# A change to a kernel

A Trainium2 kernel in raw Bass. Each change is traced through the code before it is run; then its result is given, and at the end why.

## The inputs

The reference program's inputs, by name, type and shape:

~~~text
L0_attn_x: float32 [4, 256, 256]
L0_attn_Wq: float32 [128, 256]
L0_attn_Wk: float32 [128, 256]
L0_attn_Wv: float32 [256, 256]
L0_attn_Wog: float32 [256, 256]
L0_attn_Wig: float32 [8, 256]
L0_attn_big: float32 [8]
L0_attn_Wfg: float32 [8, 256]
L0_attn_bfg: float32 [8]
L0_attn_gamma: float32 [8, 32]
L0_attn_Wout: float32 [256, 256]
L0_ffn_router_w: float32 [16, 256]
L0_ffn_expert_bias: float32 [16]
L0_ffn_gate_proj: float32 [16, 256, 224]
L0_ffn_up_proj: float32 [16, 256, 224]
L0_ffn_down_proj: float32 [16, 224, 256]
L1_attn_Wq: float32 [128, 256]
L1_attn_Wk: float32 [128, 256]
L1_attn_Wkg1: float32 [16, 256]
L1_attn_Wkg2: float32 [128, 16]
L1_attn_bkg2: float32 [128]
L1_attn_Wv: float32 [256, 256]
L1_attn_Wg: float32 [256, 256]
L1_attn_bg: float32 [256]
L1_attn_Wo: float32 [256, 256]
L1_ffn_gate_weight: float32 [32, 256]
L1_ffn_gate_up_proj: float32 [32, 192, 256]
L1_ffn_down_proj: float32 [32, 256, 96]
L1_ffn_layer_alpha: float32 []
~~~

## The kernel

This version passes the check below. Parts that the changes do not touch are left out, as marked.

~~~python
import itertools
from contextlib import ExitStack
import concourse.bass as bass
from concourse import mybir
ALU = mybir.AluOpType
ACT = mybir.ActivationFunctionType
F32 = mybir.dt.float32
F32R = mybir.dt.float32r
BF16 = mybir.dt.bfloat16
U32 = mybir.dt.uint32
I32 = mybir.dt.int32
AX_X = mybir.AxisListType.X
P = 128
BANK = 512
def build_kernel(nc, a, out):
    B, S, D = a["x"].shape
    T = B * S
    NT = T // P
    KD = D // P
    TB = S // P
    HALF = NT // 2
# ... lines 22 to 34 left out
    E0, I0 = a["gateup0"].shape[0], a["gateup0"].shape[2] // 2
    PAIR, QUAD = 2, 4
    E1, I1 = a["gateup1"].shape[0] * QUAD, a["gateup1"].shape[2] // 2 // QUAD
# ... lines 38 to 41 left out
    with ExitStack() as ctx:
        def sb(name, shape, dt=F32):
            return ctx.enter_context(nc.sbuf_tensor(name, shape, dt))
        def sem(name):
            return ctx.enter_context(nc.semaphore(name))
        PS = ctx.enter_context(nc.psum_tensor("PS", [P, 8, BANK], F32))
        def bank(n):
            return PS[:, n, :]
        TOP0 = 4
        SLOT_TILES = (T * TOP0 - E0) // P + E0
        FEWEST = T * TOP0 // P
        TABLE = 48
        xg = nc.dram_tensor("xg", (E0 * T, D), F32).ap()
        yg = nc.dram_tensor("yg", (SLOT_TILES * P, D), F32).ap()
# ... lines 56 to 66 left out
        bg = sb("bg", [1, D])
        wkg2 = sb("wkg2", [16, P])
        iota_e = sb("iota_e", [P, E1])
        first8 = sb("first8", [P, 8])
        sums = sb("sums", [P, E0 + E1 + NH1])
        wr_sum = sums[:, 0:E0 + E1]
        head_sum = sums[:, E0 + E1:E0 + E1 + NH1]
        block2 = sb("block2", [P, 2, 2 * NH1])
        sel0 = sb("sel0", [P, B * NH0], F32R)
        rep1 = sb("rep1", [P, 8, P], F32R)
        earlier = sb("earlier", [P, P], BF16)
# ... lines 78 to 85 stand in the diff
        XL = sb("XL", [P, KD, T], F32R)
        HTH, HTL = XH, XL
        OGATE = sb("OGATE", [P, NT, D])
        HC = sb("HC", [P, NT, D])
        QT = sb("QT", [P, T])
        LT = QT[0:2 * (E0 + E1), :]
        VXC = NT * NH0 * (DV0 + 1)
        FA_WORDS = KD * T + KD * W0C + VXC + DV0 + 2 * T + KD * D + 2 * BANK
        SQ = sb("SQ", [P, 4, D])
        FA = sb("FA", [P, FA_WORDS])
        at = 0
        def take(n):
            nonlocal at
            at += n
            return FA[:, at - n:at]
# ... lines 101 to 113 left out
        OT = take(KD * T).rearrange("p (k t) -> p k t", k=KD)
        GLA_WORDS = at
        packed_at = FA[:, 0:NT * E0 * TOP0].rearrange("p (t e k) -> p t e k", t=NT, e=E0)
        packed_sum = FA[:, 512:512 + NT * TOP0]
        packed_off = FA[:, 576:576 + E0]
        passed = FA[0:1, 1024:1024 + TABLE * E0].rearrange("p (i e) -> p i e", i=TABLE)
# ... lines 120 to 129 stand in the diff
        MD = 2 * D
        SLOT = 2 * MG + 2 * MD
# ... lines 132 to 141 left out
        W1T = XB[:, :, :].rearrange("p t d -> p (t d)")[:, 0:KD * W1C].rearrange("p (k n) -> p k n", k=KD)
# ... lines 143 to 147 left out
        WRT = sb("WRT", [P, KD, E0 + E1])
        WRC = E0 + E1
        WRS = sb("WRS", [P, KD, 2 * WRC], F32R)
        GI = sb("GI", [P, S])
        GF = sb("GF", [P, S])
        slots_f = GI[:, 0:NT * TOP0]
        ranked = GF[:, 0:HALF * E0 * TOP0].rearrange("p (t e k) -> p t e k", t=HALF, e=E0)
        etiles, elast, efirst = [GI[:, NT * TOP0 + n * E0:NT * TOP0 + (n + 1) * E0] for n in range(3)]
# ... lines 156 to 177 left out
        LG = sb("LG", [P, NT, E1])
        PR = sb("PR", [P, NT, E1])
        picks = PR[:].rearrange("p t e -> p (t e)").bitcast(BF16).rearrange("p (t e k) -> p t e k", t=NT, e=E0)
        EQ = sb("EQ", [P, NT, E1])
        rsum = sb("rsum", [P, NT])
        rbest = sb("rbest", [P, NT])
        top = sb("top", [P, NT, 8])
        tix = sb("tix", [P, NT, 8], U32)
        slots, packed = [tix[:].rearrange("p t k -> p (t k)")[:, c:c + NT * TOP0] for c in (0, NT * TOP0)]
        tif = sb("tif", [P, NT, 8])
        t1 = sb("t1", [P, NT, 8])
# ... lines 189 to 194 stand in the diff
        SIL = sb("SIL", [P, 2, 256])
        WEIGHTS = [WW[:, 0, :], WW[:, 1, :], WW[:, 2, :], SIL[:].rearrange("p a c -> p (a c)")[:, 0:3 * P]]
# ... lines 197 to 242 left out
        dve_chain = sem("dve_chain")
# ... lines 244 to 268 left out
        x_act = sem("x_act")
# ... lines 270 to 272 left out
        rt_exp = sem("rt_exp")
        weights_ready = sem("weights_ready")
# ... lines 275 to 302 left out
        xg_zero = sem("xg_zero")
        mask_ready = sem("mask_ready")
# ... lines 305 to 311 stand in the diff
        gu_split = sem("gu_split")
        sx_tp = sem("sx_tp")
# ... lines 314 to 323 left out
        back_used = sem("back_used")
        stored_to = sem("stored_to")
        yg_zero = sem("yg_zero")
# ... lines 327 to 329 left out
            def link(self, ins):
                ins.then_inc(self.s, 1)
                self.n += 1
                self.eng.wait_ge(self.s, self.n)
# ... lines 334 to 341 left out
        def col(ap, n):
            return ap.unsqueeze(2).broadcast_to([P, ap.shape[1], n])
# ... lines 344 to 346 left out
        def wait_x(eng, n, t):
            before = (n - 1) * (NT // 2)
            if t // 2 % 2:
                eng.wait_ge(x_act, NT + before + 2 * (t // 4) + t % 2 + 1)
            else:
                eng.wait_ge(x_dve, before + 2 * (t // 4) + t % 2 + 1)
        class Moe:
            def __init__(self, n, E, I, pair, parts, chunks, top):
# ... lines 355 to 364 left out
            def part(self, u, j):
# ... lines 366 to 370 left out
            def buffers(self, par):
# ... lines 372 to 378 left out
                else:
                    g = [FA[:, 0:n], RA[:, 0:n], RA[:, n:2 * n]]
                    d = [FA[:, GLA_WORDS:GLA_WORDS + self.dcols], RA[:, 2 * n:2 * n + self.dcols],
                         flat(W1H)[:, 0:self.dcols]]
                return g + d
        MOES = [Moe(0, E0, I0, 1, 1, 2, 4), Moe(1, E1, I1, PAIR, QUAD // PAIR, 3, 8)]
# ... lines 385 to 411 left out
                        fn((pos - lag) % m.body, base + m.total + pos - lag)
        LN_BASE = (0, 2, 2 + NT // 2, 3 + NT // 2)
# ... lines 414 to 419 stand in the diff
        FOLD_COPY_AT, FOLD_AT = 4, 8
        SCALE_AT, SCALED_AT = 3 * NH0, 4 * NH0 - 2
# ... lines 422 to 424 left out
        def _(sp):
            sp.dma_start(XT, a["xT"].rearrange("(k p) t -> p k t", p=P)).then_inc(ld_xt, 16)
            sp.dma_start(W0T, a["w0T"].rearrange("(k p) n -> p k n", p=P)).then_inc(ld_w0, 16)
            consts = [(ident[:], a["ident"]), (identb[:], a["identb"]), (futb[:], a["futb"]),
                      (head_masks[:], a["head_masks"]), (gate_b[:], a["gate_b"]), (gamma[:], a["gamma"]),
                      (bias_r0[:], a["bias_r0"]), (alpha[:], a["alpha"]), (bkg[:], a["bkg"]), (bg[:], a["bg"]),
                      (wkg2[:], a["wkg2T"]), (iota_e[:], a["iota_e"]), (first8[:], a["first8"]),
# ... lines 432 to 439 left out
            def load_expert(m, e, par, free_at):
# ... lines 441 to 444 left out
                sp.dma_start(land_g.rearrange("p (k c) -> p k c", k=KD),
                             gate_up[bass.ds(e, 1)].rearrange("o (k p) i -> p (o k) i", p=P)
                             ).then_inc(ld_exp[par], 16)
                sp.dma_start(land_d.rearrange("p (c d) -> p c d", d=D),
                             src[bass.ds(e, 1)].rearrange("o (c p) d -> p (o c) d", p=m.IP)
# ... lines 450 to 463 left out
        def _(pool):
# ... lines 465 to 475 left out
            ch.link(pool.memset(round_mark[:], 0.0))
# ... lines 477 to 487 left out
            def split_expert(m, par, loaded, free_at, ordinal):
# ... lines 489 to 491 left out
                pool.tensor_tensor(round_mark[:, 0:1], round_mark[:, 1:2], round_mark[:, 2:3], ALU.add)
# ... lines 493 to 506 left out
            pool.tensor_tensor(round_mark[:, 0:1], round_mark[:, 1:2], round_mark[:, 2:3], ALU.add).then_inc(gu_split, 3)
            ch.n += 6
            for t in range(NT):
                pool.wait_ge(hc_ready, t + 1)
                pool.tensor_tensor(OGATE[:, t, :], OGATE[:, t, :], HC[:, t, :], ALU.mult).then_inc(og_ready, 1)
# ... lines 512 to 526 stand in the diff
                g, gh, gl, d, dh, dl = m.slot(e)
                pool.wait_ge(ld_exp[e % 2], loads * (e // 2 + 1))
                pool.wait_ge(sgu_done, free_at)
                pool.tensor_tensor(round_mark[:, 0:1], round_mark[:, 1:2], round_mark[:, 2:3], ALU.add)
# ... lines 531 to 534 left out
                pool.tensor_tensor(round_mark[:, 0:1], round_mark[:, 1:2], round_mark[:, 2:3], ALU.add)
                pool.tensor_scalar(dh, d, 1.0, 0.0, ALU.mult, ALU.add).then_inc(pool_chain, 1)
                pool.wait_ge(pool_chain, chained + 2 * e + 2)
# ... lines 538 to 558 stand in the diff
            pool.wait_ge(q_ready, 4)
            g, gh, gl, d, dh, dl = m.buffers(0)
            done = chained + 2 * EB[1]
# ... lines 562 to 579 left out
            pool.wait_ge(weights_ready, 2)
# ... lines 581 to 586 left out
        def _(act):
# ... lines 588 to 601 left out
            act.dma_start(xg.rearrange("(n p) d -> p n d", p=P),
                          EQ[:].rearrange("p t e -> p (t e)").unsqueeze(1).broadcast_to([P, E0 * NT, D])
                          ).then_inc(xg_zero, 16)
            ch.link(act.activation(GF[:], bank(1)[:, 0:S], ACT.Tanh, bias=gate_bs[:, 1:2], scale=1.0 / CAP))
            ch.link(act.activation(GF[:], GF[:], ACT.Exp, scale=-CAP))
# ... lines 607 to 611 left out
            for t in range(NT):
                act.wait_ge(vo_mm, t + 1)
                act.activation(VX[:, t, :, 0:DV0], bank(6 + t % 2)[:, 0:D].rearrange("p (h v) -> p h v", h=NH0), ACT.Copy)
                act.activation(OGATE[:, t, :], bank(6 + t % 2)[:, D:2 * D], ACT.Sigmoid).then_inc(vo_done, 1)
            act.wait_ge(nl_ready, 1)
            act.activation(NL[:], NL[:], ACT.Exp).then_inc(floor_ready, 1)
# ... lines 618 to 627 left out
            def half_x(f):
                for t in range(f * HALF, (f + 1) * HALF):
                    act.wait_ge(lg_ready, t + 1)
                    act.activation(XB[:, t, :], y_bank(t)[:, 0:D], ACT.Identity, bias=nb[:, t:t + 1],
                                   scale=rstd[:, t:t + 1]).then_inc(x_act, 1)
            def half_rstd(f):
                tiles = slice(f * HALF, (f + 1) * HALF)
                act.wait_ge(ln_var, f + 1)
                act.activation(rstd[:, tiles], rv[:, tiles], ACT.Sqrt).then_inc(ln_rstd, 1)
            for u in range((B + 1) * NH0):
                b, h = u // NH0, u % NH0
                if b < B:
                    act.wait_ge(r_ready, u + 1)
                    if u >= 2:
                        act.wait_ge(w_ready, u - 1)
                    c = 32 * b + HEAD_ORDER[h]
# ... lines 644 to 649 stand in the diff
                if b >= 1 and h == EVAC_AT:
                    act.wait_ge(av_done, b * NH0)
# ... lines 652 to 654 left out
                    if b == B:
                        for p in range(HALF // 2):
                            turned_hi(p)
                        warm(ACT.Sqrt)
                if b >= 1 and h in SQUARE_AT:
                    square((b - 1) * TB + SQUARE_AT.index(h))
            def head_rstd(n, nh, tiles=slice(0, NT)):
# ... lines 662 to 664 left out
                act.activation(hr[:, tiles, 0:nh], hr[:, tiles, 0:nh], ACT.Sqrt).then_inc(rstd_ready, 1)
# ... lines 666 to 670 left out
            def layernorm(n, dst):
# ... lines 672 to 675 left out
                for t in range(NT):
                    if t // 2 % 2:
                        act.activation(dst[:, t, :], bank(4 + t // 2)[:, (t % 2) * D:(t % 2 + 1) * D], ACT.Identity,
                                       bias=nb[:, t:t + 1], scale=rstd[:, t:t + 1]).then_inc(x_act, 1)
                warm(ACT.Exp)
# ... lines 681 to 683 left out
            def router_exp(n, E):
                act.wait_ge(rt_max, n + 1)
                act.activation(PR[:, :, 0:E], LG[:, :, 0:E], ACT.Exp).then_inc(rt_exp, 1)
                warm(ACT.Silu)
            def moe_act(m):
                IP, I = m.IP, m.I
                def silu(pos, u, j):
                    s, q = (pos * m.parts + j) % 2, m.part(u, j)
# ... lines 692 to 700 left out
            room = xg.rearrange("(n p) d -> n p d", p=P)
            rows = {}
            row_regs = [act.alloc_register(f"row{j}") for j in range(ROWS_AT_ONCE)]
            def load_tile(i):
                if i % ROWS_AT_ONCE == 0:
# ... lines 706 to 716 stand in the diff
                I, IP, IC, N = MOES[0].I, MOES[0].IP, MOES[0].IC, SLOT_TILES
                def tokens_hi(i):
                    act.wait_ge(sx_tp, i + 1)
# ... lines 720 to 730 stand in the diff
                for i in range(N + 3):
                    if i + 1 < N:
# ... lines 733 to 751 left out
                    if 0 <= i - 2 < N:
                        v = i - 2
                        act.wait_ge(tiles_done, v + 1)
                        if v >= 4:
                            act.wait_ge(yg_st[v % 4], 16 * (v // 4))
                        act.activation(YO[:, v % 4, :], bank(6 + v % 2)[:, 0:D], ACT.Copy).then_inc(y_evac, 1)
            def layernorm_pairs(dst, hi):
                warm(ACT.Sqrt)
                for p in range(NT // 2):
# ... lines 761 to 763 left out
                    if p % 2:
                        act.wait_ge(ln_bias, LN_BASE[1] + p + 1)
                        for t in (2 * p, 2 * p + 1):
                            act.activation(dst[:, t, :], XB[:, t, :], ACT.Identity, bias=nb[:, t:t + 1],
                                           scale=rstd[:, t:t + 1]).then_inc(x_act, 1)
# ... lines 769 to 772 left out
            head_rstd(0, NH0, slice(HALF, NT))
# ... lines 774 to 776 left out
            for p in range(HALF // 2, NT // 2):
                turned_hi(p)
            half_rstd(1)
# ... lines 780 to 786 stand in the diff
            for hf in range(2):
                act.wait_ge(g_mm, hf + 1)
# ... lines 789 to 795 left out
            for hf in range(2):
                act.wait_ge(kg_abs, hf + 1)
                exps = ch.mark(act.activation(KGL[:, halves[hf]], KGL[:, halves[hf]], ACT.Exp, scale=-1.0))
# ... lines 799 to 804 left out
            for hf in range(2):
                act.wait_ge(kg_log_sigmoid, hf + 1)
                act.activation(DEC[:, halves[hf]], KG[:, halves[hf]], ACT.Exp, scale=1.0 / GATE_NORM
# ... lines 808 to 812 left out
            for p in range(NT // 2):
                act.wait_ge(og_mm, p + 1)
                act.activation(OGATE[:, 2 * p:2 * p + 2, :], bank(6 + p % 2).rearrange("p (t d) -> p t d", t=2),
# ... lines 816 to 823 left out
            layernorm(2, XB)
            hi_parts(3, XH)
            evacuate_logits()
            router_exp(1, E1)
# ... lines 828 to 830 left out
        def _(dve):
            ch = Counter(dve, dve_chain)
            dve.memset(zb[:], 0.0).then_inc(zb_set, 1)
            dve.memset(EQ[:], 0.0).then_inc(zero_set, 1)
# ... lines 835 to 901 left out
            def head_var(n, nh, eps, src, tiles=slice(0, NT)):
                ch.link(dve.tensor_scalar(hs[:, tiles, 0:nh], src, nh / D, eps, ALU.mult, ALU.add))
                dve.reciprocal(hr[:, tiles, 0:nh], hs[:, tiles, 0:nh]).then_inc(var_ready, 1)
            early, early_rest = hs[:, 0:HALF, 0:NH0], hs[:, 0:HALF, NH0:2 * NH0]
            early_scale, early_square = hr[:, 0:HALF, 0:NH0], hr[:, 0:HALF, NH0:2 * NH0]
            def early_guess():
                dve.wait_ge(sq_read, HALF)
# ... lines 909 to 931 left out
            def half_tiles(f):
                return range(f * HALF, (f + 1) * HALF)
# ... lines 934 to 936 left out
            def half_var(f, stats):
                tiles = slice(f * HALF, (f + 1) * HALF)
                ch.need(stats)
                for t in half_tiles(f):
                    ins = dve.bn_aggr(mv[:, t, :], st[:, t, :])
                ch.link(ins)
                ch.link(dve.tensor_scalar(rv[:, tiles], mv[:, tiles, 1], EPS_LN, None, ALU.add))
                dve.reciprocal(rv[:, tiles], rv[:, tiles]).then_inc(ln_var, 1)
            def half_logits(f):
                tiles = slice(f * HALF, (f + 1) * HALF)
                dve.wait_ge(ln_rstd, f + 1)
                dve.scalar_tensor_tensor(out=nb[:, tiles], in0=mv[:, tiles, 0], scalar=-1.0, in1=rstd[:, tiles],
                                         op0=ALU.mult, op1=ALU.mult).then_inc(ln_bias, 1)
                dve.wait_ge(ln_bias, f + 1)
                for t in half_tiles(f):
                    ins = dve.scalar_tensor_tensor(out=LG[:, t, E0:2 * E0], in0=wr0_sum, scalar=nb[:, t:t + 1],
                                                   in1=bias_r0[:], op0=ALU.mult, op1=ALU.add)
                ch.link(ins)
                for t in half_tiles(f):
                    dve.scalar_tensor_tensor(out=LG[:, t, 0:E0], in0=y_bank(t)[:, D:DR], scalar=rstd[:, t:t + 1],
                                             in1=LG[:, t, E0:2 * E0], op0=ALU.mult, op1=ALU.add).then_inc(lg_ready, 1)
            def half_picks(f):
                tiles = slice(f * HALF, (f + 1) * HALF)
                for t in half_tiles(f):
                    dve.wait_ge(lg_ready, t + 1)
                    ins = dve.max(top[:, t, :], LG[:, t, 0:E0])
                ch.link(ins)
# ... lines 964 to 973 stand in the diff
            def half_slots(f):
                n, shape = HALF * TOP0, [P, HALF, E0, TOP0]
                dve.wait_ge(rank_mm, f + 1)
                ranks = bank(2 + f)[:, 0:HALF * E0].rearrange("p (t e) -> p t e", t=HALF)
                ch.link(dve.tensor_tensor(ranked, picks[:, f * HALF:(f + 1) * HALF], ranks.unsqueeze(3).broadcast_to(shape),
                                          ALU.mult))
                ch.link(dve.tensor_reduce(slots_f[:, f * n:(f + 1) * n].rearrange("p (t k) -> p t k", t=HALF),
                                          ranked.rearrange("p t e k -> p t k e"), AX_X, ALU.add))
# ... lines 982 to 987 stand in the diff
                ch.link(dve.tensor_copy(tile_no[:, 0:E1], iota_e[0:1, :]))
                ch.link(dve.tensor_scalar(tile_no[:, E1:TABLE], iota_e[0:1, 0:TABLE - E1], float(E1), None, ALU.add))
            for u in range((B + 1) * NH0):
# ... lines 991 to 1005 left out
                if b >= 1 and h == EVAC_AT:
# ... lines 1007 to 1010 left out
                    if b == B:
                        for p in range(HALF // 2):
                            turned_lo(p)
                if b >= 1 and h in HEADS_AT:
                    mlstm_heads((b - 1) * TB + HEADS_AT.index(h))
# ... lines 1016 to 1019 left out
                if b >= 1 and h in SUMS_AT:
                    head_sums((b - 1) * TB + SUMS_AT.index(h), NH0)
# ... lines 1022 to 1029 left out
            head_var(0, NH0, EPS_M, hs[:, HALF:NT, 0:NH0], slice(HALF, NT))
# ... lines 1031 to 1078 left out
            def softmax(n, E):
# ... lines 1080 to 1086 left out
                dve.wait_ge(rt_exp, n + 1)
# ... lines 1088 to 1101 left out
            def normalise(dst, src, k, floor):
                ch.link(dve.tensor_reduce(rsum[:], src[:, :, 0:k], AX_X, ALU.add))
                if floor is not None:
                    ch.link(dve.tensor_scalar(rsum[:], rsum[:], floor, None, ALU.max))
                ch.link(dve.reciprocal(rsum[:], rsum[:]))
                return dve.tensor_tensor(dst[:, :, 0:k], src[:, :, 0:k], col(rsum[:], k), ALU.mult)
# ... lines 1108 to 1121 left out
            def combine(m, i):
# ... lines 1123 to 1128 left out
                shape = [P, NT, e1 - e0, k]
# ... lines 1130 to 1143 left out
            def moe_dve(m):
                I, IP = m.I, m.IP
                W = I // m.pair
                def gate_up(pos, u, part):
                    s = (pos * m.parts + part) % 2
                    dve.wait_ge(sil_done, m.part(u, part) + 1)
                    if part == 0:
                        wait_past(dve, ht_done, u - 1)
                    t, first = pos % m.units, pos // m.units
                    for j in range(m.pair):
                        e = first * m.group + part * m.pair + j
                        if isinstance(u, int):
                            c = CW[:, t, e:e + 1]
                        else:
                            round_ = (u - (UB[m.n] + pos)) // m.units
                            c = CW[:, t, bass.ds(round_ * m.group + e, 1)]
                        h = (part * m.pair + j) * W
# ... lines 1161 to 1172 left out
            def tile_tables():
                counts = bank(3)[:, HALF * E0:(HALF + 1) * E0]
                big = float(1 << 23)
# ... lines 1176 to 1178 left out
                ch.link(dve.tensor_tensor_scan(elast, etiles, etiles, 0.0, ALU.add, ALU.max))
                dve.tensor_tensor(efirst, elast, etiles, ALU.subtract)
                shape = [1, TABLE, E0]
                dve.wait_ge(w_split, 5)
                dve.tensor_scalar(room_left, etiles[0:1, :], -1.0, float(NT), ALU.mult, ALU.add)
# ... lines 1184 to 1213 stand in the diff
                def tokens_lo(i):
                    dve.wait_ge(sx_hi, i + 1)
                    c = slice((i % 8) * P, (i % 8 + 1) * P)
                    dve.tensor_tensor(XL[:, :, c], bank(2 + i % 2)[:, 0:D].rearrange("p (k c) -> p k c", k=KD),
                                      XH[:, :, c].bitcast(F32), ALU.subtract).then_inc(sx_lo, 1)
                tokens_lo(0)
                for i in range(N + 1):
                    if i + 1 < N:
                        tokens_lo(i + 1)
                    if i < N:
                        dve.wait_ge(ssil_done, i + 1)
                        if i >= 2:
                            dve.wait_ge(sht_done, i - 1)
                        dve.tensor_tensor(HH[:, i % 2, 0:I], SIL[:, i % 2, 0:I], bank(i % 2)[:, I:2 * I], ALU.mult
                                          ).then_inc(sh_ready, 1)
                    if i >= 1:
                        v = i - 1
# ... lines 1231 to 1241 stand in the diff
                            ins.then_inc(back_used, 1)
                        else:
                            ch.link(ins)
                    dve.wait_ge(back_used, t + 1)
                    return ch.mark(dve.bn_stats(st[:, t, :], XB[:, t, :]))
# ... lines 1247 to 1253 left out
                def scale(p):
# ... lines 1255 to 1258 left out
                    if p % 2 == 0:
                        for t in (2 * p, 2 * p + 1):
                            dve.tensor_scalar(dst[:, t, :], XB[:, t, :], mv[:, t, 0:1], rstd[:, t:t + 1], ALU.subtract,
# ... lines 1262 to 1276 left out
                    ch.need(stats)
                    variance(p)
# ... lines 1279 to 1292 stand in the diff
                dve.tensor_scalar(KG[:, hf * BANK:(hf + 1) * BANK], bank(6 + hf), bkg[:, 0:1], None,
                                  ALU.add).then_inc(g_read, 1)
# ... lines 1295 to 1319 left out
            for r in range(4):
                dve.wait_ge(yg_st[r], 16 * len(range(r, SLOT_TILES, 4)))
# ... lines 1322 to 1357 left out
            normalise(t2, t1, 8, 1e-12).then_inc(weights_ready, 1)
            dve.wait_ge(weights_ready, 2)
# ... lines 1360 to 1365 left out
        def _(pe):
            def mm3(o, lhs, rhs, start, stop):
                n = 3 * len(lhs)
                i = 0
                for (lh, ll), (rh, rl) in zip(lhs, rhs):
                    for l, r in ((lh, rh), (lh, rl), (ll, rh)):
                        ins = pe.matmul(o, l, r, start=start and i == 0, stop=stop and i == n - 1,
                                        skip_group_check=True)
# ... lines 1374 to 1411 left out
            def decays(u):
# ... lines 1413 to 1419 left out
                pe.matmul(own, identb[:], futb[:].unsqueeze(1).broadcast_to([P, 2, P]), start=False, stop=True,
                          skip_group_check=True).then_inc(r_ready, 1)
# ... lines 1422 to 1460 left out
            def fold_products():
# ... lines 1462 to 1465 left out
                one = VXF[:, DV0:DV0 + 1].broadcast_to([P, P])
                for k in range(KD + 1):
                    for n in range(KD):
                        c = (k * KD + n) * P
                        ins = pe.matmul(bank(7)[:, k * E0:(k + 1) * E0], turned[:, c:c + P] if k < KD else one,
                                        WRT[:, n, 0:E0], start=(k == 0 and n == 0), stop=(n == KD - 1),
                                        skip_group_check=True)
# ... lines 1473 to 1481 left out
            def project_tile(t):
                o, c = y_bank(t), slice(t * P, (t + 1) * P)
                pe.wait_ge(lo_done, t // 2 + 1)
                pe.matmul(o[:, 0:D], ident[:], XA[:, t, :], start=True, stop=True, skip_group_check=True)
                for k in range(KD):
                    pe.matmul(o[:, D:DR], XT[:, k, c], WRT[:, k, 0:E0], start=False, stop=False, skip_group_check=True)
                lhs = [(HTH[:, k, c], HTL[:, k, c]) for k in range(KD)]
                mm3(o[:, 0:DR], lhs, ws(WO0H, WO0L, 0, DR), False, True).then_inc(y_done, 1)
            def ranks(f):
                pe.wait_ge(mask_ready, f + 1)
                pe.wait_ge(x_act, 2 + f)
                out = bank(2 + f)
                first, more = f * HALF, f
                tiles = lambda c0, n: out[:, c0 * E0:(c0 + n) * E0].rearrange("p (n e) -> p n e", n=n)
                taken = lambda t: chosen[:, t * E0:(t + 1) * E0].unsqueeze(1)
                pe.matmul(out[:, 0:HALF * E0], earlier[:], chosen[:, first * E0:(first + HALF) * E0], start=True, stop=False,
                          skip_group_check=True)
                for t in range(first + HALF - 1 + more):
                    at = max(t + 1 - first, 0)
                    n = HALF + more - at
                    pe.matmul(tiles(at, n), onesb, taken(t).broadcast_to([P, n, E0]), start=False, stop=False,
# ... lines 1503 to 1508 stand in the diff
                if b >= 1:
                    pe.wait_ge(hc_ready, b * TB)
# ... lines 1511 to 1519 left out
            for p in range((B + 1) * NH0 // 2):
# ... lines 1521 to 1533 left out
                if u == B * NH0 + EVAC_AT - 1:
                    for q in range(HALF // 2):
# ... lines 1536 to 1571 left out
            def moe_pe(m):
# ... lines 1573 to 1576 left out
                def gate_up(pos, u, j):
# ... lines 1578 to 1581 left out
                    wait_past(pe, h_ready, m.part(u, j) - 1)
# ... lines 1583 to 1586 left out
                def turn(pos, u):
                    s = pos % 2
                    pe.wait_ge(h_ready, m.part(u, m.parts - 1) + 1)
# ... lines 1590 to 1604 left out
            def sparse_pe():
# ... lines 1606 to 1633 left out
                def down(i):
# ... lines 1635 to 1639 left out
                    dh, dl = [W3[0:IP, bass.ds(pars[i], 1), c:c + MD].rearrange("p o (c d) -> p (o c) d", c=IC)
# ... lines 1641 to 1659 left out
            for t in range(HALF):
# ... lines 1661 to 1663 left out
            for q in range(HALF // 2, NT // 2):
                heads_turned(q)
            for t in range(HALF, NT):
                if t == NT - 2:
# ... lines 1668 to 1673 stand in the diff
            def feature_major(b0, c, done, after=None):
                for hf in range(2):
# ... lines 1676 to 1687 left out
            def spread(v):
# ... lines 1689 to 1691 left out
                for hf in range(2):
                    for i, part in enumerate((VTH, VTL)):
                        ins = pe.matmul(bank(2 * s + hf), rep1[:, v % 8, :], part[:, v // 8, hf * BANK:(hf + 1) * BANK],
# ... lines 1695 to 1713 left out
            def output_gate(t):
# ... lines 1715 to 1722 left out
                if t % 2:
                    for part in (BGH, BGL):
                        ins = pe.matmul(b, rep1[0:1, 0, 0:1].broadcast_to([1, P]),
                                        part.unsqueeze(1).broadcast_to([1, 2, D]), start=False, stop=True,
                                        skip_group_check=True)
# ... lines 1728 to 1758 left out
            for p in range(NT // 2):
                for t in range(2):
                    for k in range(KD):
                        o, part = bank(p)[:, (2 * t + k) * P:(2 * t + k + 1) * P], OT[:, k, (2 * p + t) * P:(2 * p + t + 1) * P]
# ... lines 1763 to 1773 left out
            transposes(3, XB, lambda t: wait_x(pe, 2, t))
# ... lines 1775 to 1781 left out
    B, S, D = g["L0_attn_x"].shape
    P = 128
# ... lines 1784 to 1854 left out
~~~

## The check

Each version is built for the chip and then run in the instruction-level simulator with its race detector on. The run must end, and the outputs must be finite and agree with the reference within bounds. A version can fail by a data race, a semaphore race, a deadlock, NaN or inf, wrong values, a read of memory that it has not written, or a refusal by the build. The simulator fills memory that was never written with NaN and refuses most reads of bytes that still belong to an earlier tile.

## Change 1, to the kernel above

~~~diff
--- before.py
+++ after.py
@@ -78,8 +78,9 @@
         tile_no = sb("tile_no", [1, TABLE])
         chosen, onesb = zb[:, 0:NT * E0], zb[:, NT * E0:NT * E0 + P]
         room_first = zb[0:1, NT * E0 + P:NT * E0 + P + E0]
-        tile_needs, tiles_to, tile_rows, stores_to = [
-            bg[:, c:c + n].bitcast(I32) for c, n in ((0, TABLE), (TABLE, E0), (TABLE + E0, TABLE), (2 * TABLE + E0, 2))]
+        tile_needs, tile_rows, tile_level, tiles_to, stores_to = [
+            bg[:, c:c + n].bitcast(I32) for c, n in ((0, TABLE), (TABLE, TABLE), (2 * TABLE, TABLE), (3 * TABLE, E0),
+                                                     (3 * TABLE + E0, 2 * TOP0))]
         XA = sb("XA", [P, NT, D])
         XB = sb("XB", [P, NT, D])
         XH = sb("XH", [P, KD, T], F32R)
@@ -120,10 +121,12 @@
         tile_no_f = FA[0:1, 1024 + TABLE * E0:1024 + TABLE * E0 + TABLE]
         room_left = FA[0:1, 1856:1856 + E0]
         row_f = FA[0:1, 1920:1920 + TABLE]
-        fours = FA[0:1, 1984:1985]
+        fours = FA[0:1, 1872:1872 + TOP0]
+        reached = FA[0:1, 1984:1984 + E0 * TOP0]
         XG = FA[:, 2048:3072].rearrange("p (s d) -> p s d", s=4)
         YO = FA[:, 3072:4096].rearrange("p (s d) -> p s d", s=4)
         BACK = [FA[:, c:c + 4 * D].rearrange("p (s d) -> p s d", s=4) for c in (4096, 5120, 6144, 7168, 8192, 0, 1024)]
+        BACK.append(OGATE[:, 0:4, :])
         OSQ = [SQ[:].rearrange("p a d -> p (a d)"), QS[:, 0, :]]
         KG, KGL = OT[:, 0, :], OT[:, 1, :]
         MG = KD * 2 * I0
@@ -189,6 +192,7 @@
         t2 = sb("t2", [P, NT, 8])
         t3 = sb("t3", [P, NT, 8])
         CW = sb("CW", [P, NT, E1])
+        iota_down = CW[:].rearrange("p t e -> p (t e)")[:, 0:E0]
         EG = sb("EG", [P, 2, MG])
         ED = sb("ED", [P, 2, MD])
         round_mark = sb("round_mark", [P, 3])
@@ -305,7 +309,9 @@
         rank_mm = sem("rank_mm")
         slots_ready = sem("slots_ready")
         tables_ready = sem("tables_ready")
-        scattered = sem("scattered")
+        scattered = [sem(f"scattered{k}") for k in range(TOP0)]
+        level = sem("level")
+        picked_mm = sem("picked_mm")
         xg_ld = [sem(f"xg_ld{i}") for i in range(4)]
         yg_st = [sem(f"yg_st{i}") for i in range(4)]
         back_ld = [sem(f"back_ld{i}") for i in range(len(BACK))]
@@ -414,6 +420,9 @@
         SQUARES_AT = 12
         LATE_VALUES_AT = 3
         DISPATCH_AT = 7
+        YG_ZERO_AT = 28
+        EARLY_TILES = 12
+        WEIGH_AT, PACK_AT, STORES_AT = (8, 10, 12), (14, 16, 18), 20
         ROWS_AT_ONCE = 4
         FLOOR_AT, EVAC_AT, TOKENS_AT = 2, 1, 4
         HEADS_AT, SQUARE_AT, SUMS_AT = (4, 5), (5, 6), (6, 7)
@@ -512,15 +521,35 @@
             split(BGH, BGL, bg[:]).then_inc(w_split, 1)
             chained = ch.n - 6
             pool.wait_ge(xg_zero, 16)
-            for t in range(NT):
-                if t % HALF == 0:
-                    pool.wait_ge(slots_ready, t // HALF + 1)
-                pool.wait_ge(x_act, t + 1)
-                for k in range(TOP0):
-                    n = t * TOP0 + k
-                    pool.indirect_dma_start(
-                        out=xg, out_offset=bass.IndirectOffsetOnAxis(ap=slots[:, n:n + 1], axis=0),
-                        in_=XB[:, t, :], in_offset=None).then_inc(scattered, 16)
+            def scatter(t, k):
+                n = t * TOP0 + k
+                pool.indirect_dma_start(
+                    out=xg, out_offset=bass.IndirectOffsetOnAxis(ap=slots[:, n:n + 1], axis=0),
+                    in_=XB[:, t, :], in_offset=None).then_inc(scattered[k], 16)
+            def landed(k):
+                pool.wait_ge(scattered[k], 16 * NT)
+                if k > 0:
+                    pool.wait_ge(level, k)
+                pool.tensor_tensor(round_mark[:, 0:1], round_mark[:, 1:2], round_mark[:, 2:3], ALU.add).then_inc(level, 1)
+            pool.wait_ge(slots_ready, 1)
+            pool.wait_ge(x_act, HALF)
+            for k in range(TOP0 - 1):
+                for t in range(HALF):
+                    scatter(t, k)
+            for t in range(HALF // 2):
+                scatter(t, TOP0 - 1)
+            pool.wait_ge(slots_ready, 2)
+            pool.wait_ge(x_act, NT)
+            for k in range(TOP0 - 1):
+                for t in range(HALF, NT):
+                    scatter(t, k)
+                    if k > 0 and t == HALF + 1:
+                        landed(k - 1)
+            for t in range(HALF // 2, NT):
+                scatter(t, TOP0 - 1)
+                if t == HALF // 2 + 1:
+                    landed(TOP0 - 2)
+            landed(TOP0 - 1)
             pool.wait_ge(tables_ready, 1)
             for e in range(3, m.E):
                 free_at = pool.value_load(tiles_to[0:1, e - 3:e - 2], min_val=1, max_val=SLOT_TILES)
@@ -538,21 +567,20 @@
                 pool.tensor_tensor(dl, d, dh.bitcast(F32), ALU.subtract).then_inc(exp_split, 1)
             pool.wait_ge(packed_ready, 1)
             most = [16 * len(range(r, SLOT_TILES, 4)) for r in (0, 3)]
-            stores = [pool.value_load(stores_to[0:1, n:n + 1], min_val=16, max_val=most[n]) for n in range(2)]
-            for r in range(4):
-                pool.wait_ge(yg_st[r], stores[r // 3])
-                pool.tensor_tensor(round_mark[:, 0:1], round_mark[:, 1:2], round_mark[:, 2:3], ALU.add
-                                   ).then_inc(stored_to, 1)
-                pool.wait_ge(stored_to, r + 1)
-            for t in range(NT):
-                if t >= len(BACK):
-                    pool.wait_ge(back_used, t - len(BACK) + 1)
-                for k in range(TOP0):
+            for k in range(TOP0):
+                stores = [pool.value_load(stores_to[0:1, 2 * k + n:2 * k + n + 1], min_val=16, max_val=most[n])
+                          for n in range(2)]
+                for r in range(4):
+                    pool.wait_ge(yg_st[r], stores[r // 3])
+                    pool.tensor_tensor(round_mark[:, 0:1], round_mark[:, 1:2], round_mark[:, 2:3], ALU.add
+                                       ).then_inc(stored_to, 1)
+                    pool.wait_ge(stored_to, 4 * k + r + 1)
+                for t in range(NT):
                     n = t * TOP0 + k
                     pool.indirect_dma_start(
-                        out=BACK[t % len(BACK)][:, k, :], out_offset=None, in_=yg,
+                        out=BACK[t][:, k, :], out_offset=None, in_=yg,
                         in_offset=bass.IndirectOffsetOnAxis(ap=packed[:, n:n + 1], axis=0)
-                        ).then_inc(back_ld[t % len(BACK)], 16)
+                        ).then_inc(back_ld[t], 16)
             m = MOES[1]
             had = loads * (EB[1] // 2)
             pool.wait_ge(tiles_done, SLOT_TILES)
@@ -644,6 +672,10 @@
                     act.activation(EW[:, u % 2, 0:S], bank(u % 2)[:, 0:S], ACT.Exp, bias=ATF[:, 0, 0, c:c + 1])
                     act.activation(EW[:, u % 2, S:S + P], bank(u % 2)[:, S:S + P], ACT.Exp,
                                    bias=ATF[:, 0, 1, c:c + 1]).then_inc(e_ready, 1)
+                if u == YG_ZERO_AT:
+                    act.dma_start(yg.rearrange("(n p) d -> p n d", p=P),
+                                  EQ[:].rearrange("p t e -> p (t e)").unsqueeze(1).broadcast_to([P, SLOT_TILES, D])
+                                  ).then_inc(yg_zero, 16)
                 if u == FOLD_COPY_AT:
                     act.wait_ge(fold_tp, 1)
                     act.activation(SQ[:, 0:2, :].rearrange("p a d -> p (a d)"), bank(6), ACT.Copy).then_inc(fold_copied, 1)
@@ -706,11 +738,15 @@
                     act.load(row_regs, tile_rows[0:1, i:i + ROWS_AT_ONCE])
                     for j, reg in enumerate(row_regs):
                         rows[i + j] = act.snap(reg, min_val=0, max_val=E0 * NT - 1)
+                if i < EARLY_TILES:
+                    act.wait_ge(level, act.value_load(tile_level[0:1, i:i + 1], min_val=1, max_val=TOP0))
+                elif i == EARLY_TILES:
+                    act.wait_ge(level, TOP0)
                 act.dma_start(XG[:, i % 4, :], room[bass.ds(rows[i], 1)].rearrange("o p d -> p (o d)")
                               ).then_inc(xg_ld[i % 4], 16)
             def store_tile(i):
                 act.wait_ge(y_evac, i + 1)
-                if i == FEWEST:
+                if i == 0:
                     act.wait_ge(yg_zero, 16)
                 act.dma_start(yg[i * P:(i + 1) * P, :], YO[:, i % 4, :]).then_inc(yg_st[i % 4], 16)
             def sparse_act():
@@ -720,11 +756,7 @@
                     c = slice((i % 8) * P, (i % 8 + 1) * P)
                     act.activation(XH[:, :, c], bank(2 + i % 2)[:, 0:D].rearrange("p (k c) -> p k c", k=KD), ACT.Copy
                                    ).then_inc(sx_hi, 1)
-                act.dma_start(yg[FEWEST * P:, :].rearrange("(n p) d -> p n d", p=P),
-                              EQ[:].rearrange("p t e -> p (t e)").unsqueeze(1).broadcast_to([P, SLOT_TILES - FEWEST, D])
-                              ).then_inc(yg_zero, 16)
                 act.wait_ge(tables_ready, 1)
-                act.wait_ge(scattered, 16 * NT * TOP0)
                 for i in range(3):
                     load_tile(i)
                 tokens_hi(0)
@@ -780,7 +812,7 @@
             warm(ACT.Exp)
             half_x(1)
             act.wait_ge(rt_max, 1)
-            act.activation(t3[:, :, 0:TOP0], t1[:, :, 0:TOP0], ACT.Exp).then_inc(rt_exp, 1)
+            act.activation(LG[:, :, E0:2 * E0], LG[:, :, E0:2 * E0], ACT.Exp).then_inc(rt_exp, 1)
             warm(ACT.Silu)
             sparse_act()
             layernorm_pairs(XA, XH)
@@ -964,10 +996,13 @@
                 for t in half_tiles(f):
                     ins = dve.max_index(tix[:, t, :], top[:, t, :], LG[:, t, 0:E0])
                 ch.link(ins)
-                ch.link(dve.tensor_copy(tif[:, tiles, :], tix[:, tiles, :]))
+                ch.link(dve.tensor_scalar(t1[:, tiles, 0:TOP0], tix[:, tiles, 0:TOP0], -1.0, None, ALU.mult))
+                for t in half_tiles(f):
+                    ins = dve.max(tif[:, t, :], t1[:, t, :])
+                ch.link(ins)
                 shape = [P, HALF, E0, TOP0]
                 with nc.allow_low_precision(reason="the picks are zero or one"):
-                    ch.link(dve.tensor_tensor(picks[:, tiles], iota_e[:, 0:E0].unsqueeze(1).unsqueeze(3).broadcast_to(shape),
+                    ch.link(dve.tensor_tensor(picks[:, tiles], iota_down.unsqueeze(1).unsqueeze(3).broadcast_to(shape),
                                               tif[:, tiles, 0:TOP0].unsqueeze(2).broadcast_to(shape), ALU.is_equal))
                     dve.tensor_reduce(chosen[:, f * HALF * E0:(f + 1) * HALF * E0].rearrange("p (t e) -> p t e", t=HALF),
                                       picks[:, tiles], AX_X, ALU.add).then_inc(mask_ready, 1)
@@ -982,6 +1017,8 @@
                 dve.tensor_copy(slots[:, f * n:(f + 1) * n], slots_f[:, f * n:(f + 1) * n]).then_inc(slots_ready, 1)
             def dispatch_constants():
                 dve.memset(onesb, 1.0)
+                dve.memset(t1[:], -float(E1))
+                dve.tensor_scalar(iota_down, iota_e[:, 0:E0], -1.0, None, ALU.mult)
                 dve.tensor_scalar(room_first, iota_e[0:1, 0:E0], float(T), None, ALU.mult)
                 ch.link(dve.scalar_tensor_tensor(out=earlier[:], in0=futb[:], scalar=0.0, in1=identb[:],
                                                  op0=ALU.is_equal, op1=ALU.subtract))
@@ -1184,30 +1221,50 @@
                 ch.link(dve.tensor_tensor(passed, elast[0:1, :].unsqueeze(1).broadcast_to(shape),
                                           tile_no[:].unsqueeze(2).broadcast_to(shape), ALU.is_le))
                 dve.tensor_reduce(tile_no_f, passed, AX_X, ALU.add)
-                ch.link(dve.tensor_copy(tiles_to, elast[0:1, :]))
+                dve.tensor_copy(tiles_to, elast[0:1, :])
+                dve.wait_ge(picked_mm, 1)
+                dve.scalar_tensor_tensor(
+                    out=reached.rearrange("p (e k) -> p e k", e=E0),
+                    in0=bank(4)[0:1, 0:E0 * TOP0].rearrange("p (e k) -> p e k", e=E0), scalar=1.0,
+                    in1=elast[0:1, :].unsqueeze(2).broadcast_to([1, E0, TOP0]), op0=ALU.min, op1=ALU.mult)
+                dve.tensor_scalar(tile_level, tile_no_f, TOP0 - 1.0, 1.0, ALU.min, ALU.add)
                 ch.link(dve.tensor_scalar(tile_needs, tile_no_f, E0 - 1.0, 1.0, ALU.min, ALU.add))
                 ch.link(dve.tensor_tensor(passed, passed, room_left.unsqueeze(1).broadcast_to(shape), ALU.mult))
                 ch.link(dve.tensor_reduce(row_f, passed, AX_X, ALU.add))
                 ch.link(dve.tensor_tensor(row_f, row_f, tile_no[:], ALU.add))
                 dve.tensor_scalar(tile_rows, row_f, E0 * NT - 1.0, None, ALU.min).then_inc(tables_ready, 1)
-            def pack_slots():
+            def pick_weights(part):
+                if part == 0:
+                    dve.wait_ge(rt_exp, 1)
+                    ch.link(dve.tensor_tensor(packed_at, picks, LG[:, :, E0:2 * E0].unsqueeze(3).broadcast_to(
+                        [P, NT, E0, TOP0]), ALU.mult))
+                elif part == 1:
+                    ch.link(dve.tensor_reduce(t3[:, :, 0:TOP0], packed_at.rearrange("p t e k -> p t k e"), AX_X, ALU.add))
+                else:
+                    normalise(t2, t3, TOP0, None).then_inc(weights_ready, 1)
+            def pack_slots(part):
                 shape = [P, NT, E0, TOP0]
-                ch.link(dve.scalar_tensor_tensor(out=packed_off, in0=iota_e[:, 0:E0], scalar=-float(NT), in1=efirst,
-                                                 op0=ALU.mult, op1=ALU.add))
-                ch.link(dve.tensor_scalar(packed_off, packed_off, float(P), None, ALU.mult))
-                ch.link(dve.tensor_tensor(packed_at, picks,
-                                          packed_off.unsqueeze(1).unsqueeze(3).broadcast_to(shape), ALU.mult))
-                ch.link(dve.tensor_reduce(packed_sum.rearrange("p (t k) -> p t k", t=NT),
-                                          packed_at.rearrange("p t e k -> p t k e"), AX_X, ALU.add))
-                ch.link(dve.tensor_tensor(packed_sum, packed_sum, slots_f, ALU.add))
-                dve.tensor_copy(packed, packed_sum)
-                last = elast[0:1, E0 - 1:E0]
+                if part == 0:
+                    ch.link(dve.scalar_tensor_tensor(out=packed_off, in0=iota_e[:, 0:E0], scalar=-float(NT), in1=efirst,
+                                                     op0=ALU.mult, op1=ALU.add))
+                    ch.link(dve.tensor_scalar(packed_off, packed_off, float(P), None, ALU.mult))
+                    ch.link(dve.tensor_tensor(packed_at, picks,
+                                              packed_off.unsqueeze(1).unsqueeze(3).broadcast_to(shape), ALU.mult))
+                elif part == 1:
+                    ch.link(dve.tensor_reduce(packed_sum.rearrange("p (t k) -> p t k", t=NT),
+                                              packed_at.rearrange("p t e k -> p t k e"), AX_X, ALU.add))
+                else:
+                    ch.link(dve.tensor_tensor(packed_sum, packed_sum, slots_f, ALU.add))
+                    dve.tensor_copy(packed, packed_sum)
+            def store_counts():
                 big = float(1 << 23)
-                ch.link(dve.tensor_scalar(fours, last, 1.6, 0.25, ALU.add, ALU.mult))
+                ch.link(dve.tensor_reduce(fours, reached.rearrange("p (e k) -> p k e", e=E0), AX_X, ALU.max))
+                ch.link(dve.tensor_scalar(fours, fours, 1.6, 0.25, ALU.add, ALU.mult))
                 ch.link(dve.tensor_scalar(fours, fours, big, None, ALU.add))
                 ch.link(dve.tensor_scalar(fours, fours, -big, 16.0, ALU.add, ALU.mult))
-                dve.tensor_copy(stores_to[:, 0:1], fours)
-                dve.tensor_scalar(stores_to[:, 1:2], fours, 16.0 * len(range(3, SLOT_TILES, 4)), None, ALU.min
+                to = stores_to.rearrange("p (k n) -> p k n", n=2)
+                dve.tensor_copy(to[:, :, 0], fours)
+                dve.tensor_scalar(to[:, :, 1], fours, 16.0 * len(range(3, SLOT_TILES, 4)), None, ALU.min
                                   ).then_inc(packed_ready, 1)
             def sparse_dve():
                 I, IP, IC, N = MOES[0].I, MOES[0].IP, MOES[0].IC, SLOT_TILES
@@ -1231,11 +1288,17 @@
                         dve.wait_ge(shh_done, v + 1)
                         dve.tensor_tensor(EHL[0:IP, v % 2, 0:IC * P], bank(4 + v % 2)[0:IP, 0:IC * P],
                                           EHH[0:IP, v % 2, 0:IC * P].bitcast(F32), ALU.subtract).then_inc(shl_done, 1)
+                    if i in WEIGH_AT:
+                        pick_weights(WEIGH_AT.index(i))
+                    if i in PACK_AT:
+                        pack_slots(PACK_AT.index(i))
+                    if i == STORES_AT:
+                        store_counts()
             def combine_tokens(dst, lo, hi):
                 def weigh(t):
-                    dve.wait_ge(back_ld[t % len(BACK)], 16 * TOP0 * (t // len(BACK) + 1))
+                    dve.wait_ge(back_ld[t], 16 * TOP0)
                     for k in range(TOP0):
-                        ins = dve.scalar_tensor_tensor(out=XB[:, t, :], in0=BACK[t % len(BACK)][:, k, :],
+                        ins = dve.scalar_tensor_tensor(out=XB[:, t, :], in0=BACK[t][:, k, :],
                                                        scalar=t2[:, t, k:k + 1], in1=XB[:, t, :], op0=ALU.mult,
                                                        op1=ALU.add)
                         if k == TOP0 - 1:
@@ -1279,14 +1342,11 @@
                 scale(NT // 2 - 1)
                 low(NT // 2 - 1)
             dve.wait_ge(slots_ready, 2)
-            dve.tensor_tensor(t1[:, :, 0:TOP0], top[:, :, 0:TOP0], top[:, :, 0:1].broadcast_to([P, NT, TOP0]),
+            dve.tensor_tensor(LG[:, :, E0:2 * E0], LG[:, :, 0:E0], top[:, :, 0:1].broadcast_to([P, NT, E0]),
                               ALU.subtract).then_inc(rt_max, 1)
             tile_tables()
-            pack_slots()
-            dve.wait_ge(rt_exp, 1)
-            normalise(t2, t3, TOP0, None).then_inc(weights_ready, 1)
+            sparse_dve()
             dve.wait_ge(weights_ready, 1)
-            sparse_dve()
             combine_tokens(XA, XL, XH)
             for hf in range(2):
                 dve.wait_ge(g_mm, 3 + hf)
@@ -1503,6 +1563,12 @@
                               skip_group_check=True)
                 pe.matmul(tiles(0, HALF), onesb[0:1, :], room_first.unsqueeze(1).broadcast_to([1, HALF, E0]), start=False,
                           stop=True, skip_group_check=True).then_inc(rank_mm, 1)
+            def picked_experts():
+                pe.wait_ge(x_act, HALF)
+                for t in range(NT):
+                    ins = pe.matmul(bank(4)[:, 0:E0 * TOP0], onesb, picks[:, t].rearrange("p e k -> p (e k)"),
+                                    start=(t == 0), stop=(t == NT - 1), skip_group_check=True)
+                ins.then_inc(picked_mm, 1)
             def heads_to_tokens(b):
                 pe.wait_ge(ao_evac, 2 * (b + 1))
                 pe.wait_ge(fold_ready, 1)
@@ -1668,6 +1734,7 @@
                     pe.wait_ge(lo_done, NT // 2)
                 project_tile(t)
             ranks(1)
+            picked_experts()
             sparse_pe()
             transposes(1, XA, lambda t: wait_x(pe, 1, t))
             pe.wait_ge(w_split, 4)
~~~

### Trace

1. The hunks in order.
   - bg is re-cut into tile_needs, tile_rows, tile_level, tiles_to and stores_to (now 2*TOP0 wide).
   - In FA, fours moves to 1872, reached is new at 1984, and BACK gains OGATE[:, 0:4].
   - iota_down is new, in CW.
   - scattered becomes four semaphores; level and picked_mm are new.
   - New step constants are added.
   - Pool scatters go by level with landed(k).
   - Pool gathers go by level with stores_to pairs.
   - yg is zeroed whole, at u == 28.
   - load_tile waits on level, and store_tile(0) waits on yg_zero.
   - The exp moves to LG[:, :, E0:2*E0].
   - Picks are sorted through t1 and tif.
   - tile_tables adds reached (from bank 4) and tile_level.
   - Weights, packing and store counts move into sparse_dve at steps 8 to 20.
   - combine uses BACK[t]; PE gains picked_experts.

2. Sizes. YO gives 4*D = 1024, so D = 256. Two entries in HEADS_AT suggest TB = 2 and S = 256. packed_at must end at 512, which fits NT = 8, E0 = 16 and T = 1024; then B = 4. SUMS_AT reaches head 7, so NH0 = 8 fits. SLOT_TILES = (4096-16)//128+16 = 47. These values are inferred from the printed layout.

3. Do the new cuts fit? bg uses 3*48+16+8 = 168 of 256 words. passed is 1024..1792, tile_no_f ends at 1840, room_left is 1856..1872, fours 1872..1876, row_f 1920..1968, reached 1984..2048, and XG starts at 2048. All are disjoint. The bg writes follow `dve.wait_ge(w_split, 5)`, as the earlier tables did.

4. Is u == 28 ever reached? `range((B + 1) * NH0)` is 0..39, so yes. The source is EQ, NT*E1 words, and the old code read it as zeros later than this. The destination has 47 tiles per partition. `act.wait_ge(yg_zero, 16)` before store 0 orders zeroing before every store, and the gathers follow through yg_st.

5. Sorting. t1 holds -index in columns 0..3 and -E1 in columns 4..7 from the memset. `dve.max` returns descending values, so the lowest expert comes first and the fillers last. iota_down equals -e, so `is_equal` matches. The memset and iota_down precede a linked instruction in dispatch_constants. ranks uses only chosen, which does not depend on order within a token. slots and packed both use the new picks order, and so do the weights.

6. Weights. DVE writes LG[:, :, E0:2*E0] = logit - top, ACT exponentiates it after rt_max 1, and DVE waits rt_exp 1 at i = 8. picks selects, the reduce over e fills t3, and normalise fills t2. packed_at is reused at i = 14, after the linked reduce at 10. The weights_ready counts stay 1, then 2. This closes.

7. picked_experts: eight bf16 matmuls, 64 columns each, into bank 4. Is bank 4 free? y_bank is left out, but ranks(f) waits `x_act, 2 + f` for bank 2+f. Tile 2 would be in bank 4, covered by `pe.wait_ge(x_act, HALF)`. picks is complete because ranks(1) waited mask_ready 2. DVE reads bank 4 after picked_mm. The next PE use of bank 4 in the sparse part needs sh_ready, which DVE issues after tile_tables. The read has one PSUM input, which the Trainium skill's PSUM page allows.

8. Levels. With ascending choices, expert e can be choice k only when k <= e. tile_level is min(e, 3)+1: expert 0 waits 1, expert 1 waits 2, experts 3 and up wait 4. Tile 12 waits TOP0 and later tiles follow on the same queue. So each loaded tile has all its scatters landed.

9. Scatter counts. Half 0 issues k = 0..2 for t = 0..3, then k = 3 for t = 0, 1. Half 1 issues k = 0 for t = 4..7; at k = 1, t = 5 landed(0) runs; at k = 2, t = 5 landed(1). k = 3 covers t = 2..7 with landed(2) at t = 3, then landed(3). Each scattered[k] receives 8*16 = 128 and is waited at 128 only, after all eight are issued, so an early completion cannot meet it.

10. Does concurrent use of xg race? Scatters now run beside loads of other tiles' rows. The rows are disjoint by expert region. The passing code already gathered from yg while stores past the last used tile continued, so the check did not refuse disjoint rows under an indirect access.

11. Does round_mark race? landed(k) writes round_mark[:, 0:1] and orders itself with `pool.wait_ge(level, k)`. After landed(3) nothing waits level 4 on Pool. The e = 3 round_mark write follows waits on tables_ready, ld_exp and sgu_done >= tiles_to[0]. Expert 0's tiles need only level 1, so sgu_done does not prove level 4. This is a write after write on one engine, same partitions, with no wait between. The Trainium skill's GPSIMD page warns about a read of partitions written by a different core. Here each core rewrites its own 16 partitions, in its own instruction order, and the value written is the same sum of two zeros. Whether the detector reports such a pair is not settled by printed lines, so the place stays open as a moderate risk.

12. Store counts. reached is elast[e] where expert e has any k-th pick, and its maximum gives the last tile needed. (last+1.6)/4 rounded: 1→1, 4→1.4→1, 5→1.65→2, 47→12.15→12, the ceiling of last/4. Class 3 is clipped to 11*16. All four classes are waited at or above their need. One store per class is in flight, since ACT waits yg_st before reusing YO. stored_to is waited at 4k+r+1, up to 16. This closes.

13. Gather destinations. BACK[5] and BACK[6] cover packed_sum, reached and fours. packed_ready is raised by the last store_counts operation, after their final reads. BACK[7] is OGATE; its layer-0 readers precede the sparse part. The layer-1 ACT write follows og_mm, which PE reaches after transposing tile 7, whose value needed BACK[7]. back_ld[t] is waited at 64, all four gathers. Each BACK is used once, so the removed back_used wait is not missed.

14. Deadlock? Pool waits for scatters, then tables_ready. DVE's tables need PE's picked_mm, which needs x_act 4. ACT's loads need level. DVE reaches i = 20 without needing Pool's gathers, and ACT's stores do not wait for gathers. No cycle appears.

15. Forecast. The riskiest new data access is the early load of an xg tile. The ascending sort together with tile_level = min(e, 3)+1 closes it. The one open place is the unordered round_mark rewrite after landed(3); it is harmless in value and on the same cores. A pass is more likely than a race report.

Verdict before the run: it passes the check (chance of passing: 66 in 100).

### Result

The version failed with a data race.

~~~text
RaceCondition: Single-core race (core 0)
READ(FA) without proper synchronization with prior op WRITE(FA) which is DVE instruction #238, but this READ is only synchronized with DVE instructions through #237.
Prior Instruction I-3364 : DVE TensorReduce wait:S[dve_chain]>=92 out=[dt.float32@FA_set+1792:[[9440, 1], [1, 48]]] in=[dt.float32@FA_set+1024:[[9440, 1], [16, 48], [1, 16]]] op=AluOpType.add axis=AxisListType.X 
Current Instruction I-3368 : DVE TensorScalarPtr out=[dt.int32@bg_set+96:[[256, 1], [1, 48]]] in=[dt.float32@FA_set+1792:[[9440, 1], [1, 48]], 3, 1] op0=AluOpType.min reverse0=False op1=AluOpType.add reverse1=False apply_transpose=False is_tensor_scalar_addr=False is_scalar_tensor_tensor=False is_tensor_tensor_scan=False negate_second_output=False 
~~~

## Trying a fix

The message names two DVE instructions. I-3364, #238, is the `tensor_reduce` that writes `tile_no_f` (FA 1792, 48 words); I-3368 is the `tensor_scalar` that reads it for `tile_level` (bg 96), synchronised only through #237. Before the change, `ch.link` on the `tiles_to` copy followed the reduce, and its wait ordered the read for `tile_needs`. The change unlinked that copy. `dve.wait_ge(picked_mm, 1)` does not cover the reduce, and the next link, on `tile_needs`, comes after the read. A repair needs a DVE completion wait between reduce and read; the copy's old link gives it for both later reads. A like gap is mended too: after `landed(TOP0 - 1)` nothing on Pool waits for level 4 before the expert loop writes `round_mark` again.

~~~diff
--- before.py
+++ after.py
@@ -551,4 +551,5 @@
                     landed(TOP0 - 2)
             landed(TOP0 - 1)
+            pool.wait_ge(level, TOP0)
             pool.wait_ge(tables_ready, 1)
             for e in range(3, m.E):
@@ -1222,5 +1223,5 @@
                                           tile_no[:].unsqueeze(2).broadcast_to(shape), ALU.is_le))
                 dve.tensor_reduce(tile_no_f, passed, AX_X, ALU.add)
-                dve.tensor_copy(tiles_to, elast[0:1, :])
+                ch.link(dve.tensor_copy(tiles_to, elast[0:1, :]))
                 dve.wait_ge(picked_mm, 1)
                 dve.scalar_tensor_tensor(
~~~

The restored link waits past instruction #238 before `tile_level` and `tile_needs` read `tile_no_f`. The link's count and wait rise together. The Pool wait for level 4 is met by the fourth `landed` call just issued, so neither wait can deadlock. The main remaining risk is a fault hidden behind this one, such as early loads of xg beside indirect scatters, or a bank 4 or FA reuse resting on left-out lines. Chance of passing: 77 in 100.

The patched version passed the check.

The run bears out that the restored link closes the reported pair, and the check found no further fault in the version with both added waits; the patched version was not run on a chip. The patch cures the fault and keeps every part of the change except the unlinked `tiles_to` copy. The overlap given up is that of the `tiles_to` copy, and of the last `landed` add, with what follows. The added Pool wait was not tested alone, so its need is not proven.

## Why change 1 failed

The rule is near the one on the Trainium skill's VectorE page: a read-after-write between two DVE instructions needs a wait or an explicit drain. A DVE wait on a later linked instruction also covers the unlinked writes before it, since that queue is strict FIFO; this protected the reduce before the change. The page also measured that one intervening DVE op removes the stale read. Two stand here, so likely only the checker objects. These shapes were not run on a chip.

The trace in hindsight. No step visited the link removed from the `tiles_to` copy. Step 3 used `tile_no_f` only as an address range, and step 8 took "tile_level is min(e, 3)+1" from its value without asking whether the DVE had waited for the reduce. The diff prints the removed `ch.link`, the unlinked reduce just above it and the new reader below `dve.wait_ge(picked_mm, 1)`. Listing what each wait covers would have shown the gap. Step 7 checked that same wait only for bank 4. Step 15 was therefore wrong to call the `round_mark` rewrite "the one open place".

Step 11 named a second place, the unordered rewrite of `round_mark[:, 0:1]` after `landed(3)`. The patched version closes it with `pool.wait_ge(level, TOP0)`. Whether the checker would have reported it alone was not run. Its argument that each core rewrites its own partitions in order holds for two writes of the same operand range.

The sums of steps 3, 9 and 12 recount correctly.

To carry over. When a change drops a chained wait from a DVE instruction, look for a read-after-write like this one: list every earlier unlinked DVE write that the wait also covered, and check each later access to the same bytes up to the next chained wait; a wait on another engine's semaphore raised independently of those writes does not replace it.
